# A change to a kernel

A Trainium2 kernel in Tile. Each change is traced through the code before it is run; then its result is given, and at the end why.

## The inputs

From the reference program:

~~~python
kernel_name = 'mk_conv_preact_d2_conv_nchw128_1a9ae1'
~~~

The reference program's inputs, by name, type and shape:

~~~text
x: float32 [16, 128, 64, 64]
L0_conv_g_pos: float32 [3, 128, 128, 3, 3]
L0_conv_g_neg: float32 [3, 128, 128, 3, 3]
L0_conv_bias: float32 [128]
L0_conv_input_factor: float32 []
L0_conv_output_factor: float32 []
L1_conv_Wq: float32 [64, 128]
L1_conv_Wk: float32 [64, 128]
L1_conv_Wv: float32 [64, 128]
L1_conv_B: float32 [64, 64]
L1_conv_Wm: float32 [128, 64]
~~~

## The kernel

This version passes the check below.

~~~python
from contextlib import ExitStack
import numpy as np
import concourse.bass as bass
import concourse.tile as tile
from concourse import mybir
from concourse._compat import with_exitstack
FP = mybir.dt.float32
I32 = mybir.dt.int32
I16 = mybir.dt.int16
I8 = mybir.dt.int8
AF = mybir.ActivationFunctionType
ALU = mybir.AluOpType
AX = mybir.AxisListType
LEVELS = 127.0
VOLT = 0.6 / 127.0
LIN = float(np.float32(0.01)) * 256.0 * VOLT
CUB = LIN * 0.1 * VOLT * VOLT
QMAX = 16.0 * 256.0
EPS = 1e-5
LAST = """
    xn0 xn1 kp0 qp0 vp0 ek0 qp1 ekv0 xn2 den0 num0 kp1 g0 u0 vp1 ek1 o10 ln0 den1 ekv1 ex0 xn3 kp2
    o20 g1 o30 num1 op0 ek2 u1 vp2 xa0 o11 ln1 xb0 ex1 den2 ekv2 o21 num2 qp2 g2 o31 kp3 op1 u2 ek3
    o12 ln2 vp3 xa1 ex2 xb1 den3 ekv3 o22 num3 qp3 g3 o32 u3 op2 ln3 o13 xa2 ex3 xb2 o23 o33 op3
    xa3 xb3
"""
RECIP = float(0x7EF311C7)
RSQRT = float(0x5F3759DF)
@with_exitstack
def conv_preact_kernel(
    ctx: ExitStack,
    tc: tile.TileContext,
    x: bass.AP,
    g_pos: bass.AP,
    g_neg: bass.AP,
    bias: bass.AP,
    in_f: bass.AP,
    out_f: bass.AP,
    wq_t: bass.AP,
    wk_t: bass.AP,
    wv_t: bass.AP,
    b_t: bass.AP,
    wm_t: bass.AP,
    out: bass.AP,
):
    nc = tc.nc
    B, C, H, W = x.shape
    IC = wq_t.shape[1]
    P = 128
    HW = H * W
    N = 512
    CH = 1024
    NCH = HW // CH
    NX = 2
    GS = C // 32
    T = H // 4
    W2 = W // 2
    RW = 2 * (W2 + 1)
    const = ctx.enter_context(tc.tile_pool(name="const", bufs=1))
    xpool = ctx.enter_context(tc.tile_pool(name="xp", bufs=NX))
    x2pool = ctx.enter_context(tc.tile_pool(name="x2", bufs=4))
    small = ctx.enter_context(tc.tile_pool(name="small", bufs=2))
    one = ctx.enter_context(tc.tile_pool(name="one", bufs=1))
    work = ctx.enter_context(tc.tile_pool(name="work", bufs=2))
    spool = ctx.enter_context(tc.tile_pool(name="sp", bufs=2))
    dpool = ctx.enter_context(tc.tile_pool(name="dp", bufs=4))
    ps = ctx.enter_context(tc.tile_pool(name="ps", bufs=1, space=bass.MemoryType.PSUM))
    ps_z = ctx.enter_context(tc.tile_pool(name="ps_z", bufs=2, space=bass.MemoryType.PSUM))
    nc.scalar.preload_act_table_set("natural_log_exp_and_others")
    def load(pool, b, q, nm, eng):
        t = pool.tile([P, CH], FP, tag="x", name=f"{nm}_{b}_{q}")
        eng.dma_start(t, x[b].rearrange("c h w -> c (h w)")[:, bass.ts(q, CH)])
        return t
    v = const.tile([P, 2, T, RW], FP, name="v")
    cd = const.tile([P, 4, T, 2 * W2], FP, name="cd")
    cs = const.tile([P, 4, T * W2], FP, name="cs")
    cq = const.tile([P, 4, T * W2], FP, name="cq")
    gmat = const.tile([P, T, 4, RW], FP, name="gmat")
    emat = const.tile([P, T, 2, RW], FP, name="emat")
    f = const.tile([P, 38, RW], FP, name="f")
    xfirst = [load(xpool, 0, 0, "xi", nc.sync), load(xpool, 0, 1, "xi", nc.scalar)]
    scratch = gmat.rearrange("p a b c -> p (a b c)")
    for q, eng in ((2, nc.sync), (3, nc.scalar)):
        t = scratch[:, (q - 2) * CH : (q - 1) * CH]
        eng.dma_start(t, x[0].rearrange("c h w -> c (h w)")[:, bass.ts(q, CH)])
        xfirst.append(t)
    inf = const.tile([P, 1], FP, name="inf")
    nc.gpsimd.dma_start(inf, in_f.partition_broadcast(P))
    ofs = const.tile([P, 1], FP, name="ofs")
    nc.gpsimd.dma_start(ofs, out_f.partition_broadcast(P))
    bias_sb = const.tile([P, 1], FP, name="bias_sb")
    nc.gpsimd.dma_start(bias_sb, bias)
    grp = const.tile([P, C // GS, GS], FP, name="grp")
    nc.gpsimd.memset(grp, 1.0 / GS)
    nc.gpsimd.affine_select(
        out=grp, in_=grp, compare_op=ALU.is_ge, fill=0.0, base=0,
        pattern=[[-GS, C // GS], [0, GS]], channel_multiplier=1,
    )
    nc.gpsimd.affine_select(
        out=grp, in_=grp, compare_op=ALU.is_ge, fill=0.0, base=GS - 1,
        pattern=[[GS, C // GS], [0, GS]], channel_multiplier=-1,
    )
    grp2 = grp.rearrange("p a b -> p (a b)")
    magic = const.tile([P, 1], FP, name="magic")
    nc.gpsimd.memset(magic, RECIP)
    ns = []
    for k in range(2):
        n = const.tile([P, 16, RW], I16, name=f"n_{k}")
        nc.gpsimd.memset(n, 0.0)
        ns.append(n)
    us, ud = [], []
    loaded = []
    def load_weights(i, g, gn):
        nc.sync.dma_start(g, g_pos[:, i].rearrange("c y x o -> c (y x) o"))
        (nc.scalar if i == 0 else nc.sync).dma_start(gn, g_neg[:, i].rearrange("c y x o -> c (y x) o"))
        loaded.append((g, gn))
    def weights(i):
        for _ in weight_steps(i):
            pass
    def weight_steps(i):
        g, gn = loaded[i]
        (nc.gpsimd if i == 0 else nc.vector).tensor_tensor(g, g, gn, ALU.subtract)
        u = const.tile([P, 4, 4, C], FP, name=f"us_{i}")
        w = const.tile([P, 2, 3, C], FP, name=f"ud_{i}")
        g0, g1, g2 = (g.rearrange("p (y x) o -> p x y o", x=3)[:, k] for k in range(3))
        r = gn.rearrange("p (x y) o -> p x y o", x=3)
        nc.scalar.activation(r[:, 1], g1, AF.Copy, scale=-1.0 / 6.0)
        yield
        nc.vector.tensor_tensor(r[:, 0], g0, g2, ALU.add)
        nc.vector.scalar_tensor_tensor(u[:, 0, 0:3], r[:, 0], -1.0 / 6.0, r[:, 1], ALU.mult, ALU.add)
        nc.vector.scalar_tensor_tensor(u[:, 1, 0:3], r[:, 0], -1.0 / 6.0, r[:, 1], ALU.mult, ALU.subtract)
        yield
        nc.vector.scalar_tensor_tensor(r[:, 2], g2, 4.0, g0, ALU.mult, ALU.add)
        nc.scalar.activation(r[:, 0], g1, AF.Copy, scale=1.0 / 12.0)
        nc.vector.scalar_tensor_tensor(u[:, 2, 0:3], r[:, 2], 1.0 / 24.0, r[:, 0], ALU.mult, ALU.add)
        nc.vector.scalar_tensor_tensor(u[:, 3, 0:3], r[:, 2], 1.0 / 24.0, r[:, 0], ALU.mult, ALU.subtract)
        nc.scalar.activation(w[:, 0], g0, AF.Copy, scale=0.25)
        nc.scalar.activation(w[:, 1], g2, AF.Copy)
        yield
        flat = lambda a: a.rearrange("p a o -> p (a o)")
        e = flat(g)[:, 0 : 4 * C].rearrange("p (a o) -> p a o", o=C)
        h = flat(g)[:, 4 * C : 8 * C].rearrange("p (a o) -> p a o", o=C)
        nc.vector.tensor_tensor(e, u[:, :, 0], u[:, :, 2], ALU.add)
        nc.scalar.activation(h, u[:, :, 1], AF.Copy, scale=0.5)
        nc.scalar.activation(u[:, :, 3], u[:, :, 2], AF.Copy, scale=-1.0)
        nc.vector.scalar_tensor_tensor(u[:, :, 1], e, 0.5, h, ALU.mult, ALU.add)
        nc.vector.scalar_tensor_tensor(u[:, :, 2], e, 0.5, h, ALU.mult, ALU.subtract)
        us.append(u)
        ud.append(w)
        yield
    def layer1_weights():
        w3 = const.tile([P, 3, IC], FP, name="w3")
        for k, src in enumerate((wq_t, wk_t, wv_t)):
            nc.scalar.dma_start(w3[:, k], src)
        wm = const.tile([P, C], FP, name="wm")
        braw = const.tile([P, IC], FP, name="braw")
        for h in range(2):
            nc.scalar.dma_start(wm[h * IC : (h + 1) * IC, :], wm_t)
            nc.scalar.dma_start(braw[h * IC : (h + 1) * IC, :], b_t)
        eb = const.tile([P, P], FP, name="eb")
        nc.gpsimd.memset(eb, 0.0)
        for h in range(2):
            r = slice(h * IC, (h + 1) * IC)
            nc.scalar.activation(eb[r, r], braw[r, :], AF.Exp)
        return w3[:, 0], w3[:, 1], w3[:, 2], wm, eb
    def group_norm(mean, ms, nm, factor=None, add=None, fill=lambda: None):
        sm = lambda k: small.tile([P, 1], FP, tag=k, name=k + nm)
        if add is not None:
            mb = sm("mb")
            nc.vector.tensor_tensor(mb, mean, add, ALU.add)
            mean = mb
        pm = ps_z.tile([P, N], FP, tag="z", name=f"pm{nm}")
        nc.tensor.matmul(pm[:, 0:1], grp2, mean, start=True, stop=True)
        fill()
        m = sm("m")
        nc.vector.tensor_copy(m, pm[:, 0:1])
        d = sm("d")
        nc.vector.tensor_tensor(d, mean, m, ALU.subtract)
        sq = sm("sq")
        nc.vector.scalar_tensor_tensor(sq, d, d, ms, ALU.mult, ALU.add)
        pv = ps_z.tile([P, N], FP, tag="z", name=f"pv{nm}")
        nc.tensor.matmul(pv[:, 0:1], grp2, sq, start=True, stop=True)
        fill()
        var = sm("v")
        nc.vector.tensor_scalar(var, pv[:, 0:1], EPS, None, ALU.add)
        y = sm("y")
        nc.vector.tensor_scalar(y.bitcast(I32), var.bitcast(I32), -0.5, RSQRT, ALU.mult, ALU.add)
        t = sm("t")
        s = sm("s")
        for k in range(3):
            nc.vector.scalar_tensor_tensor(t, y, y, var, ALU.mult, ALU.mult)
            nc.vector.tensor_scalar(t, t, -0.5, 1.5, ALU.mult, ALU.add)
            if k < 2:
                nc.vector.tensor_tensor(y, y, t, ALU.mult)
            elif factor is None:
                nc.vector.tensor_tensor(s, y, t, ALU.mult)
            else:
                nc.vector.scalar_tensor_tensor(s, y, t, factor, ALU.mult, ALU.mult)
        nb = sm("nb")
        if add is None:
            nc.vector.scalar_tensor_tensor(nb, m, -1.0, s, ALU.mult, ALU.mult)
        else:
            nc.vector.scalar_tensor_tensor(nb, add, m, s, ALU.subtract, ALU.mult)
        return s, nb
    class Input:
        def __init__(self, b):
            self.b = b
            self.st = small.tile([P, 2 * NCH, 6], FP, tag="stx", name=f"stx_{b}")
        def chunk(self, q, nm):
            return xfirst[q] if self.b == 0 else load(xpool, self.b, q, nm, nc.sync)
        def stats(self, q):
            t = self.chunk(q, "xi")
            for k in range(2):
                nc.vector.bn_stats(self.st[:, 2 * q + k, :], t[:, bass.ts(k, N)])
        def norm(self, fill=lambda: None):
            self.mv = small.tile([P, 2], FP, tag="mvx", name=f"mvx_{self.b}", bufs=3)
            nc.vector.bn_aggr(self.mv, self.st.rearrange("p a b -> p (a b)"))
            self.s, self.nb = group_norm(self.mv[:, 0:1], self.mv[:, 1:2], f"x_{self.b}", inf, fill=fill)
        def quantize(self, q, n, vector=False):
            t = self.chunk(q, "xj")
            if vector:
                for c in range(2):
                    nc.vector.tensor_scalar(
                        n[:, :, c * (W2 + 1) : c * (W2 + 1) + W2],
                        t.rearrange("p (r w c) -> p c r w", r=16, c=2)[:, c],
                        self.s, self.nb, ALU.mult, ALU.add,
                    )
            else:
                nc.scalar.activation(
                    n.rearrange("p r (c w) -> p r c w", c=2)[:, :, :, 0:W2],
                    t.rearrange("p (r w c) -> p r c w", r=16, c=2),
                    AF.Identity, bias=self.nb, scale=self.s,
                )
        def clip(self, q, n):
            n = n.rearrange("p r w -> p (r w)")
            nc.vector.tensor_scalar(n, n, LEVELS, -LEVELS, ALU.min, ALU.max)
        def square(self, q, n):
            if q == 0:
                nc.vector.memset(f[:, 0], 0.0)
            if q == 2:
                nc.scalar.activation(f[:, 0:5], f[:, 28:33], AF.Copy)
            if q == 3:
                nc.vector.memset(f[:, 37], 0.0)
            nc.scalar.activation(
                self.rows(q), n.rearrange("p r w -> p (r w)"), AF.Square, scale=float(np.sqrt(CUB))
            )
        def rows(self, q):
            r0 = (1, 17, 5, 21)[q]
            return f[:, r0 : r0 + 16].rearrange("p r w -> p (r w)")
        def value(self, q, n):
            fq = self.rows(q)
            nc.vector.scalar_tensor_tensor(fq, fq, LIN, n.rearrange("p r w -> p (r w)"), ALU.add, ALU.mult)
        def dac(self, q):
            n = ns[q % 2]
            self.quantize(q, n)
            self.clip(q, n)
            self.square(q, n)
            self.value(q, n)
        def span(self, k):
            t0, t1 = ((0, 7), (7, 16))[k]
            n = 4 * (t1 - t0)
            return slice(t0, t1), f[:, 2 : 2 + n], f[:, 0:n]
        def g_rows(self, k):
            t, hi, lo = self.span(k)
            nc.vector.tensor_tensor(
                gmat[:, t].rearrange("p t r w -> p (t r w)"),
                hi.rearrange("p r w -> p (r w)"), lo.rearrange("p r w -> p (r w)"), ALU.subtract,
            )
        def e_rows(self, k):
            t, hi, lo = self.span(k)
            tiles = lambda a: a.rearrange("p (t r) w -> p t r w", r=4)[:, :, 1:3]
            nc.vector.scalar_tensor_tensor(emat[:, t], tiles(lo), -4.0, tiles(hi), ALU.mult, ALU.add)
        def differences(self, k):
            self.g_rows(k)
            self.e_rows(k)
        def point(self, i, o):
            g, e = gmat, emat
            a, k, c = {
                0: (g[:, :, 0], -4.0, g[:, :, 2]),
                1: (e[:, :, 0], 1.0, e[:, :, 1]),
                2: (e[:, :, 0], -1.0, e[:, :, 1]),
                3: (g[:, :, 1], 2.0, g[:, :, 2]),
                4: (g[:, :, 1], -2.0, g[:, :, 2]),
                5: (g[:, :, 1], -4.0, g[:, :, 3]),
            }[i]
            nc.vector.scalar_tensor_tensor(o, a, k, c, ALU.mult, ALU.add)
        def pair(self, i):
            z = f[:, 0 : 2 * T]
            self.point(i + 1, z[:, T : 2 * T])
            self.point(i, z[:, 0:T])
            return self.columns(slice(i - 1, i + 1), z)
        def columns(self, k, z):
            ev, od = z[:, :, 0:W2], z[:, :, W2 + 1 : 2 * W2 + 1]
            flat = lambda a: a[:, k].rearrange("p i (t w) -> p (i t) w", w=W2)
            nc.vector.tensor_tensor(flat(cs), od, ev, ALU.add)
            nc.vector.tensor_tensor(flat(cq), od, ev, ALU.subtract)
            return nc.vector.tensor_tensor(
                cd[:, k].rearrange("p i t w -> p (i t) w"),
                z[:, :, 0 : 2 * W2], z[:, :, 1 : 2 * W2 + 1], ALU.subtract,
            )
    D = (W2, 0, W2 + 1, 1)
    def mm(o, w, r, start, stop):
        nc.tensor.matmul(
            o if len(r.shape) == 2 else o.rearrange("p (t w) -> p t w", w=W2), w, r,
            start=start, stop=stop, skip_group_check=True,
        )
    px = ps.tile([P, 4, N], FP, name="px")
    py = ps.tile([P, 2, N], FP, name="py")
    class Block:
        def __init__(self, b, i):
            self.b, self.i = b, i
            self.nm = f"{b}_{i}"
            self.sum, self.dif, self.ys = [None, None], [None, None], [None, None]
        def product(self, c, k, w, src, start=False, stop=False):
            i = self.pts[k]
            mm(px[:, 2 * c + k], us[self.i][:, i - 1, w], src(i - 1), start, stop)
        def first(self, h):
            self.pts = ((2, 1), (4, 3))[h]
            for k in range(2):
                self.product(0, k, 1, lambda i: cs[:, i], True, True)
            self.m1 = dpool.tile([P, 2, N], FP, tag="d", name=f"m1_{self.nm}_{h}")
            nc.scalar.activation(self.m1, px[:, 0:2], AF.Copy)
        def second(self):
            for k in range(2):
                self.product(0, k, 2, lambda i: cq[:, i], False, True)
            nc.scalar.activation(px[:, 2:4], px[:, 0:2], AF.Copy, scale=-1.0)
        def others(self, h):
            for k in range(2):
                self.product(0, k, 0, lambda i: cd[:, i, :, W2 : 2 * W2], False, True)
            for k in range(2):
                self.product(1, k, 3, lambda i: cd[:, i, :, 0:W2], False, True)
            s = spool.tile([P, 2, 2, N], FP, tag="s", name=f"s_{self.nm}_{h}")
            nc.scalar.activation(s[:, :, 0], px[:, 0:2], AF.Copy)
            nc.vector.scalar_tensor_tensor(s[:, :, 1], self.m1, 2.0, px[:, 2:4], ALU.mult, ALU.add)
            d = self.m1
            nc.vector.tensor_tensor(d, s[:, 1], s[:, 0], ALU.subtract)
            nc.vector.tensor_tensor(s[:, 1], s[:, 1], s[:, 0], ALU.add)
            self.sum[h], self.dif[h] = s[:, 1], d
        def rows(self, part):
            if self.i == 0:
                return self.acc[:, :, 1:3] if part == 0 else self.acc[:, :, 0:4:3]
            t = one.tile([P, T, 2, W], I16, tag=f"y{part}", name=f"y{part}_{self.nm}")
            return t
        def row(self, y, k):
            return y[:, :, k].rearrange("p t (w c) -> p c t w", c=2)
        def start_acc(self, acc):
            if self.i == 0:
                acc = one.tile([P, T, 4, W], I16, tag="acc", name=f"acc_{self.b}")
            self.acc = acc
            return acc
        def bounds(self, y, part):
            nc.vector.tensor_scalar(y, y, QMAX, -QMAX, ALU.min, ALU.max)
            if self.i == 0:
                nc.vector.tensor_scalar(y, y, 2.0, None, ALU.mult)
            else:
                a = self.acc[:, :, 1:3] if part == 0 else self.acc[:, :, 0:4:3]
                nc.vector.tensor_tensor(a, a, y, ALU.add)
        def row_bounds(self, h):
            y, a = self.yo[:, :, h], self.acc[:, :, 3 * h]
            nc.vector.tensor_scalar(y, y, QMAX, -QMAX, ALU.min, ALU.max)
            nc.vector.tensor_tensor(a, a, y, ALU.add)
        def t3(self, a):
            return a.rearrange("p c (t w) -> p c t w", w=W2)
        def seeds(self, h, y):
            self.ys[h] = y
            if h == 0:
                nc.vector.tensor_tensor(y, self.sum[0], self.sum[1], ALU.add)
            else:
                nc.vector.scalar_tensor_tensor(y, self.dif[1], 8.0, self.dif[0], ALU.mult, ALU.add)
        def middle(self):
            y = self.rows(0)
            for k, (a, z) in enumerate(((2.0, self.dif), (4.0, self.sum))):
                o, z0, z1 = self.row(y, k), self.t3(z[0]), self.t3(z[1])
                for c in range(2):
                    nc.vector.scalar_tensor_tensor(o[:, c], z1[:, c], a, z0[:, c], ALU.mult, ALU.add)
            self.bounds(y, 0)
        def outer(self, h, c):
            for t in range(3):
                d = D[t + c]
                mm(self.ys[h][:, c], ud[self.i][:, h, t], v[:, h, :, d : d + W2], False, t == 2)
        def take(self, h):
            if h == 0:
                self.yo = self.rows(1)
            nc.scalar.activation(self.row(self.yo, h), self.t3(self.ys[h]), AF.Copy)
    class End:
        def __init__(self, b, acc, mean):
            self.b, self.acc, self.mean = b, acc, mean
            self.m = 2 * NCH if b == B - 1 else NCH
            self.sums = small.tile([P, 2, self.m], FP, tag="sums", name=f"sums_{b}")
            self.nc = self.sm("negc")
            self.x2 = []
        def sm(self, k, n=1):
            return small.tile([P, n], FP, tag=k, name=f"{k}_{self.b}")
        def square(self, q, a, k):
            junk = work.tile([P, CH], I8, tag="junk", name=f"junk_{self.b}_{k}")
            if len(a.shape) == 2:
                o = junk
            else:
                n = a.shape[1] * a.shape[2] * a.shape[3]
                o = junk[:, 0:n].rearrange("p (t r w) -> p t r w", t=a.shape[1], r=a.shape[2])
            nc.scalar.activation(o, a, AF.Square, bias=self.nc, accum_out=self.sums[:, 1, k : k + 1])
        def chunk(self, q):
            t = x2pool.tile([P, CH], FP, tag="x", name=f"x2_{self.b}_{q}")
            self.x2.append(t)
            a = self.acc[:, 4 * q : 4 * q + 4].rearrange("p t r w -> p (t r w)")
            nc.scalar.activation(t, a, AF.Copy, scale=ofs, accum_out=self.sums[:, 0, q : q + 1])
            nc.gpsimd.dma_start(
                t, x[self.b].rearrange("c h w -> c (h w)")[:, bass.ts(q, CH)], accum_op=ALU.add
            )
            if q == 0:
                nc.vector.scalar_tensor_tensor(
                    self.nc, self.sums[:, 0, 0:1], -1.0 / CH, self.mean, ALU.mult, ALU.subtract
                )
        def load(self):
            self.x2 = [load(x2pool, self.b, q, "xr", nc.sync) for q in range(NCH)]
        def part(self, q, r, k):
            a = self.acc[:, 4 * q : 4 * q + 4, r]
            t = self.x2[q].rearrange("p (t r w) -> p t r w", t=4, r=4)[:, :, r]
            nc.vector.scalar_tensor_tensor(
                t, a, ofs, t, ALU.mult, ALU.add, accum_out=self.sums[:, 0, k : k + 1]
            )
            if k == 0:
                nc.vector.tensor_scalar(self.nc, self.sums[:, 0, 0:1], -1.0 / (CH * 3 // 4), None, ALU.mult)
            self.square(q, t, k)
        def norm(self):
            tot = self.sm("tot", 2)
            nc.vector.tensor_reduce(tot, self.sums, AX.X, ALU.add)
            nc.vector.tensor_scalar(tot, tot, 1.0 / HW, None, ALU.mult)
            if self.b < B - 1:
                nc.vector.tensor_tensor(tot[:, 0:1], tot[:, 0:1], self.mean, ALU.add)
            d = self.sm("dc")
            nc.vector.tensor_tensor(d, tot[:, 0:1], self.nc, ALU.add)
            neg = self.sm("neg")
            nc.vector.scalar_tensor_tensor(neg, d, d, tot[:, 1:2], ALU.mult, ALU.subtract)
            ms = self.sm("ms")
            nc.vector.tensor_scalar(ms, neg, -1.0, None, ALU.mult)
            return group_norm(tot[:, 0:1], ms, f"y_{self.b}", add=bias_sb)
    class Pair:
        def __init__(self, b, p, x2, s, nb):
            self.b, self.p, self.x2, self.s, self.nb = b, p, x2[p], s, nb
        def ps(self, nm):
            return ps_z.tile([P, N], FP, tag="z", name=f"{nm}_{self.b}_{self.p}")
        def sb(self, nm):
            return one.tile([P, N], FP, tag=nm, name=f"{nm}_{self.b}_{self.p}")
        def two(self):
            t = one.tile([P, 2, N], FP, tag="gu", name=f"gu_{self.b}_{self.p}")
            return t[:, 0], t[:, 1]
        def project(self, w, nm):
            t = self.ps(nm)
            for h in range(2):
                nc.tensor.matmul(
                    t[h * IC : (h + 1) * IC, :], w, self.xn[:, bass.ts(h, N)], start=True, stop=True
                )
            return t
        def norm(self):
            self.xn = one.tile([P, CH], FP, tag="xn", name=f"xn_{self.b}_{self.p}")
            nc.scalar.activation(self.xn, self.x2, AF.Identity, bias=self.nb, scale=self.s)
        def keys(self):
            kp = self.project(wk, "kp")
            vq = self.project(wv, "vp")
            self.ek = self.sb("ek")
            nc.scalar.activation(self.ek, kp, AF.Exp)
            self.ekv = self.sb("ekv")
            nc.vector.tensor_tensor(self.ekv, self.ek, vq, ALU.mult)
        def sums(self):
            den = self.ps("den")
            nc.tensor.matmul(den, eb, self.ek, start=True, stop=True)
            num = self.ps("num")
            nc.tensor.matmul(num, eb, self.ekv, start=True, stop=True)
            g, u = self.two()
            nc.scalar.activation(g.bitcast(I32), den.bitcast(I32), AF.Identity, bias=magic, scale=-1.0)
            nc.vector.tensor_tensor(u, g, den, ALU.mult)
            nc.scalar.activation(u, u, AF.Ln)
            nc.scalar.activation(u, u, AF.Exp, scale=-1.0)
            self.o = self.sb("o")
            nc.vector.tensor_tensor(self.o, g, num, ALU.mult)
            nc.vector.tensor_tensor(self.o, self.o, u, ALU.mult)
        def query(self, nxt):
            qp = self.project(wq, "qp")
            nc.vector.tensor_tensor(self.o, self.o, qp, ALU.mult)
            if nxt is not None:
                nxt.norm()
        def result(self):
            b, p = self.b, self.p
            t = one.tile([P, CH], FP, tag="gu", name=f"r_{b}_{p}")
            for h in range(2):
                op = self.ps(f"op{h}")
                r = slice(h * IC, (h + 1) * IC)
                nc.tensor.matmul(op, wm[r, :], self.o[r, :], start=True, stop=True)
                nc.scalar.activation(t[:, bass.ts(h, N)], op, AF.Identity, bias=bias_sb)
            nc.gpsimd.dma_start(self.x2, t, accum_op=ALU.add)
            nc.sync.dma_start(out[b].rearrange("c h w -> c (h w)")[:, bass.ts(p, CH)], self.x2)
    class LastPair(Pair):
        def __init__(self, b, p, x2, s, nb, z):
            super().__init__(b, p, x2, s, nb)
            self.z, self.q = z, py[:, p % 2]
            t = spool.tile([P, 4, N], FP, tag="s", name=f"t_{b}_{p}")
            self.eks, self.ekvs, self.gs, self.us = (t[:, k] for k in range(4))
            self.os = dpool.tile([P, 2, N], FP, tag="d", name=f"o_{b}_{p}")[:, 0]
            self.x = cd[:, p].rearrange("p t w -> p (t w)")
        def two_halves(self, o, w):
            for h in range(2):
                nc.tensor.matmul(o[h * IC : (h + 1) * IC, :], w, self.x[:, bass.ts(h, N)], start=True, stop=True)
        def xn(self):
            nc.scalar.activation(self.x, self.x2, AF.Identity, bias=self.nb, scale=self.s)
        def kp(self):
            self.two_halves(px[:, 0], wk)
        def vp(self):
            self.two_halves(px[:, 1], wv)
        def qp(self):
            self.two_halves(self.q, wq)
        def ek(self):
            nc.scalar.activation(self.eks, px[:, 0], AF.Exp)
        def ekv(self):
            nc.vector.tensor_tensor(self.ekvs, self.eks, px[:, 1], ALU.mult)
        def den(self):
            nc.tensor.matmul(self.z[0], eb, self.eks, start=True, stop=True)
        def num(self):
            nc.tensor.matmul(self.z[1], eb, self.ekvs, start=True, stop=True)
        def g(self):
            nc.scalar.activation(
                self.gs.bitcast(I32), self.z[0].bitcast(I32), AF.Identity, bias=magic, scale=-1.0
            )
        def u(self):
            nc.vector.tensor_tensor(self.us, self.gs, self.z[0], ALU.mult)
        def ln(self):
            nc.scalar.activation(self.us, self.us, AF.Ln)
        def ex(self):
            nc.scalar.activation(self.us, self.us, AF.Exp, scale=-1.0)
        def o1(self):
            nc.vector.tensor_tensor(self.os, self.gs, self.z[1], ALU.mult)
        def o2(self):
            nc.vector.tensor_tensor(self.os, self.os, self.us, ALU.mult)
        def o3(self):
            nc.vector.tensor_tensor(self.os, self.os, self.q, ALU.mult)
        def op(self):
            for h in range(2):
                r = slice(h * IC, (h + 1) * IC)
                nc.tensor.matmul(px[:, 2 + h], wm[r, :], self.os[r, :], start=True, stop=True)
        def add(self, h):
            p = self.p
            xj = self.x2[:, bass.ts(h, N)]
            nc.vector.scalar_tensor_tensor(xj, px[:, 2 + h], bias_sb, xj, ALU.add, ALU.add)
            nc.sync.dma_start(
                out[self.b].rearrange("c h w -> c (h w)")[:, p * CH + h * N : p * CH + (h + 1) * N], xj
            )
        def xa(self):
            self.add(0)
        def xb(self):
            self.add(1)
    def layer1_last(b, x2, s, nb):
        z = [ps_z.tile([P, N], FP, tag="z", name=f"z_{k}_last") for k in range(2)]
        pairs = {}
        with tc.manual_schedule(
            engines={mybir.EngineType.PE, mybir.EngineType.DVE, mybir.EngineType.Activation}
        ):
            for e in LAST.split():
                k, p = e[:-1], int(e[-1])
                if p not in pairs:
                    pairs[p] = LastPair(b, p, x2, s, nb, z)
                getattr(pairs[p], k)()
    def layer1_steps(b, x2, s, nb):
        pairs = [Pair(b, p, x2, s, nb) for p in range(NCH)]
        pairs[0].norm()
        for p, pair in enumerate(pairs):
            yield pair.keys
            yield pair.sums
            yield lambda: pair.query(pairs[p + 1] if p + 1 < NCH else None)
            yield pair.result
    wtile = lambda p, nm: p.tile([P, 9, C], FP, tag="s" if p is spool else "x", name=nm)
    load_weights(0, wtile(spool, "g_0"), wtile(spool, "gn_0"))
    wq, wk, wv, wm, eb = layer1_weights()
    for i in (1, 2):
        load_weights(i, wtile(x2pool, f"g_{i}"), wtile(x2pool, f"gn_{i}"))
    zero = dpool.tile([P, 2, N], FP, tag="d", name="zero")
    nc.gpsimd.memset(zero, 0.0)
    for o in (px[:, 2], px[:, 3], py[:, 0], py[:, 1]):
        nc.tensor.matmul(o, grp2, zero[:, 0], start=True, stop=True)
    cur = Input(0)
    nq = ns + [one.tile([P, 16, RW], I16, tag=f"y{k}", name=f"n_{2 + k}") for k in range(2)]
    for n in nq[2:]:
        nc.gpsimd.memset(n, 0.0)
    with tc.manual_schedule(engines={mybir.EngineType.DVE, mybir.EngineType.Activation}):
        w = weight_steps(0)
        for q in range(NCH):
            cur.stats(q)
        next(w)
        nc.vector.tensor_scalar(inf, inf, LEVELS, None, ALU.mult)
        cur.norm(lambda: next(w))
        cur.quantize(0, nq[0])
        cur.quantize(1, nq[1], vector=True)
        cur.clip(1, nq[1])
        cur.clip(0, nq[0])
        cur.square(1, nq[1])
        cur.square(0, nq[0])
        cur.quantize(2, nq[2])
        cur.quantize(3, nq[3])
        cur.value(1, nq[1])
        cur.value(0, nq[0])
        cur.clip(2, nq[2])
        cur.differences(0)
        cur.clip(3, nq[3])
        cur.square(2, nq[2])
        cur.square(3, nq[3])
        next(w)
        cur.value(2, nq[2])
        cur.value(3, nq[3])
        cur.e_rows(1)
        z = [spool.tile([P, T, RW], FP, tag="s", name=f"z_{k}") for k in range(2)]
        for k in (1, 0):
            cur.point(1 + k, z[k])
            cur.columns(slice(k, k + 1), z[k])
        cur.g_rows(1)
        last = cur.pair(3)
        nc.vector.tensor_scalar(ofs, ofs, 1.0 / 128.0, None, ALU.mult)
    cur.point(0, v[:, 0])
    cur.point(5, v[:, 1])
    steps = iter(())
    def step():
        f_ = next(steps, None)
        if f_ is not None:
            f_()
    prev = None
    accs, means = {}, {}
    nxt = None
    end = None
    for c in range(B + 1):
        if c == B:
            end = End(c - 1, accs[c - 1], None)
            end.load()
        for i in range(3):
            for h in range(2):
                k = 2 * i + h
                blk = None
                if c < B:
                    if h == 0:
                        cblk = Block(c, i)
                        accs[c] = cblk.start_acc(accs.get(c))
                    blk = cblk
                    blk.first(h)
                if prev is not None:
                    if c < B or h == 0:
                        prev.seeds(h, py)
                    if c == B and h == 0:
                        prev.seeds(1, px[:, 2:4])
                    if h == 0:
                        prev.middle()
                step()
                if prev is not None:
                    prev.outer(h, 0)
                if blk is not None:
                    blk.second()
                if prev is not None:
                    prev.outer(h, 1)
                    prev.take(h)
                    if h == 1 and c < B:
                        prev.bounds(prev.yo, 1)
                step()
                if c == B - 1 and k > 1:
                    step()
                if blk is not None:
                    blk.others(h)
                step()
                if c == 0 and k < 2:
                    with tc.issue_after(last.ins):
                        weights(k + 1)
                if 0 < c < B and k < 2:
                    cur.point(5 * k, v[:, k])
                if c + 1 < B:
                    if k == 0:
                        nxt = Input(c + 1)
                        with tc.issue_after(last.ins):
                            nxt.stats(0)
                            nxt.stats(1)
                    elif k == 1:
                        with tc.issue_after(last.ins):
                            nxt.stats(2)
                            nxt.stats(3)
                        nxt.norm()
                        means[c + 1] = nxt.mv[:, 0:1]
                    elif k == 2:
                        nxt.dac(0)
                        nxt.dac(1)
                    elif k == 3:
                        nxt.differences(0)
                        nxt.dac(2)
                        nxt.dac(3)
                    elif k == 4:
                        nxt.differences(1)
                        nxt.pair(1)
                    else:
                        nxt.pair(3)
                        cur = nxt
                if c == 0 and k == 0:
                    means[0] = cur.mv[:, 0:1]
                if c == B and k < 2:
                    prev.row_bounds(k)
                    for q in range(NCH):
                        end.part(q, slice(0, 3) if k == 0 else slice(3, 4), q + NCH * k)
                    if k == 1:
                        layer1_last(c - 1, end.x2, *end.norm())
                elif k == 1 and c > 0:
                    end = End(c - 1, accs.pop(c - 1), means.pop(c - 1))
                    for q in range(NCH):
                        end.chunk(q)
                    for q in range(NCH):
                        end.square(q, end.x2[q], q)
                    steps = layer1_steps(c - 1, end.x2, *end.norm())
                if h == 1:
                    prev = blk
                if c == B and k == 1:
                    break
def kernel(**inputs):
    import concourse.bacc as _bacc
    from concourse.bass_utils import run_bass_kernel_spmd as _run
    a = {n: np.asarray(v) for n, v in inputs.items()}
    laid = {
        "x": a["x"],
        "g_pos": a["L0_conv_g_pos"].transpose(2, 0, 3, 4, 1),
        "g_neg": a["L0_conv_g_neg"].transpose(2, 0, 3, 4, 1),
        "bias": a["L0_conv_bias"].reshape(-1, 1),
        "in_f": a["L0_conv_input_factor"].reshape(1, 1),
        "out_f": a["L0_conv_output_factor"].reshape(1, 1),
        "wq_t": a["L1_conv_Wq"].T,
        "wk_t": a["L1_conv_Wk"].T,
        "wv_t": a["L1_conv_Wv"].T,
        "b_t": a["L1_conv_B"].T,
        "wm_t": a["L1_conv_Wm"].T,
    }
    nc = _bacc.Bacc("TRN2", target_bir_lowering=False, num_devices=1)
    arrays, args = {}, []
    for name, v in laid.items():
        v = np.ascontiguousarray(v)
        arrays[f"in_{name}_dram"] = v
        args.append(
            nc.dram_tensor(f"in_{name}_dram", v.shape, mybir.dt.from_np(v.dtype), kind="ExternalInput").ap()
        )
    args.append(nc.dram_tensor("out_0_dram", laid["x"].shape, FP, kind="ExternalOutput").ap())
    with tile.TileContext(nc) as tc:
        conv_preact_kernel(tc, *args)
    r = _run(nc, [arrays], core_ids=[0])
    return r.results[0]["out_0_dram"]
~~~

## The check

Each version is built for the chip and then run in the instruction-level simulator with its race detector on. The run must end, and the outputs must be finite and agree with the reference within bounds. A version can fail by a data race, a semaphore race, a deadlock, NaN or inf, wrong values, a read of memory that it has not written, or a refusal by the build. The simulator fills memory that was never written with NaN and refuses most reads of bytes that still belong to an earlier tile. Tile gives a tile its slot at its first write; tiles of one tag take their slots in the order in which the code first writes them, while other ready work may be reordered; a deadlock over slots is found when the kernel is built.

## Change 1, to the kernel above

~~~diff
--- before.py
+++ after.py
@@ -18,10 +18,10 @@
 QMAX = 16.0 * 256.0
 EPS = 1e-5
 LAST = """
-    xn0 xn1 kp0 qp0 vp0 ek0 qp1 ekv0 xn2 den0 num0 kp1 g0 u0 vp1 ek1 o10 ln0 den1 ekv1 ex0 xn3 kp2
-    o20 g1 o30 num1 op0 ek2 u1 vp2 xa0 o11 ln1 xb0 ex1 den2 ekv2 o21 num2 qp2 g2 o31 kp3 op1 u2 ek3
-    o12 ln2 vp3 xa1 ex2 xb1 den3 ekv3 o22 num3 qp3 g3 o32 u3 op2 ln3 o13 xa2 ex3 xb2 o23 o33 op3
-    xa3 xb3
+    xn0 xn1 kp0 ek0 vp0 kp1 xn2 den0 ekv0 num0 ek1 vp1 g0 u0 den1 kp2 qp0 g1 ln0 ek2 ekv1 o10 u1
+    num1 vp2 o11 ex0 ln1 den2 ekv2 ex1 g2 o20 o21 o30 qp1 num2 xn3 u2 op0 o31 ln2 xb0 vp3 op1 o12
+    ex2 xa0 kp3 qp2 ek3 den3 xb1 o22 ekv3 num3 o32 op2 xa1 g3 u3 o13 ln3 xb2 ex3 o23 qp3 o33 op3 xa2
+    xb3 xa3
 """
 RECIP = float(0x7EF311C7)
 RSQRT = float(0x5F3759DF)
@@ -287,12 +287,16 @@
             z = f[:, 0 : 2 * T]
             self.point(i + 1, z[:, T : 2 * T])
             self.point(i, z[:, 0:T])
-            return self.columns(slice(i - 1, i + 1), z)
-        def columns(self, k, z):
+            self.column_sums(slice(i - 1, i + 1), z)
+            return self.column_differences(slice(i - 1, i + 1), z)
+        def flat(self, a, k):
+            return a[:, k].rearrange("p i (t w) -> p (i t) w", w=W2)
+        def column_sums(self, k, z):
             ev, od = z[:, :, 0:W2], z[:, :, W2 + 1 : 2 * W2 + 1]
-            flat = lambda a: a[:, k].rearrange("p i (t w) -> p (i t) w", w=W2)
-            nc.vector.tensor_tensor(flat(cs), od, ev, ALU.add)
-            nc.vector.tensor_tensor(flat(cq), od, ev, ALU.subtract)
+            nc.vector.tensor_tensor(self.flat(cs, k), od, ev, ALU.add)
+        def column_differences(self, k, z):
+            ev, od = z[:, :, 0:W2], z[:, :, W2 + 1 : 2 * W2 + 1]
+            nc.vector.tensor_tensor(self.flat(cq, k), od, ev, ALU.subtract)
             return nc.vector.tensor_tensor(
                 cd[:, k].rearrange("p i t w -> p (i t) w"),
                 z[:, :, 0 : 2 * W2], z[:, :, 1 : 2 * W2 + 1], ALU.subtract,
@@ -608,7 +612,9 @@
         z = [spool.tile([P, T, RW], FP, tag="s", name=f"z_{k}") for k in range(2)]
         for k in (1, 0):
             cur.point(1 + k, z[k])
-            cur.columns(slice(k, k + 1), z[k])
+            cur.column_sums(slice(k, k + 1), z[k])
+        for k in (1, 0):
+            cur.column_differences(slice(k, k + 1), z[k])
         cur.g_rows(1)
         last = cur.pair(3)
         nc.vector.tensor_scalar(ofs, ofs, 1.0 / 128.0, None, ALU.mult)
~~~

### Trace

**Step 1. The diff in order.**
- Hunk 1: the string `LAST` is replaced. It sets the trace order of the final pass over PE, DVE and Activation. It touches `px[0..3]`, `py[0..1]`, `z[0..1]`, `cd[:, p]`, the `t_b_p` tiles (pool `spool`, tag "s", bufs=2) and the `o_b_p` tiles (`dpool`, tag "d", bufs=4).
- Hunk 2: `columns` splits into `column_sums` (writes `cs`) and `column_differences` (writes `cq`, `cd`), with `flat` now a method. `pair` calls both.
- Hunk 3: the prologue calls `column_sums` for k=1,0, then `column_differences` for k=1,0, on `z[1]` and `z[0]` (tag "s").

**Step 2. Hunk 2, names and shapes.**
`self.flat(cs, k)` gives `a[:, k].rearrange("p i (t w) -> p (i t) w", w=W2)`, as the old lambda did. `cs` and `cq` are `[P, 4, T*W2]`. With T=16 and W2=32, a slice of one index gives `[P, 16, 32]`, and a slice of two gives `[P, 32, 32]`. `ev` and `od` have 16 or 32 rows to match. The return value is still the `cd` instruction, so `last.ins` works. `pair` emits the same three operations in the same order. Nothing changes there.

**Step 3. Hunk 3, the lifetimes of `z`.**
Could holding both z tiles longer exhaust tag "s"? There are two slots. The earlier holders are `g_0` and `gn_0`, whose last uses are in `weight_steps(0)`. Its four segments run at the first `next(w)`, at the two `fill()` calls in `cur.norm`, and at the `next(w)` after `cur.square(3, ...)`. All four precede the z writes. The DVE order becomes point(2,z1), sums(1), point(1,z0), sums(0), differences(1), differences(0). The two z tiles fill exactly two slots, and no third "s" tile is written in between. `point` reads `gmat`/`emat` and not `f`, and `cur.g_rows(1)` and `pair(3)` still come afterwards. `cq` and `cd` are complete before any matmul traced later reads them. This hunk closes.

**Step 4. The new `LAST`, first part, for operands.**
Trace: `xn0 xn1 kp0 ek0 vp0 kp1 xn2 den0 ekv0 num0 ek1 vp1 g0 u0 den1 kp2 qp0 g1 ln0 ek2 ekv1 o10 u1 num1 vp2 o11 ex0 ...`
- `px[0]`: kp0, ek0, kp1, ek1, kp2, ek2. Each read comes before the next write.
- `px[1]`: vp0, ekv0, vp1, ekv1, vp2. Also right.
- `z[0]`: den0, then g0 and u0, then den1, then g1 and u1, then den2. Right.
- `z[1]`: num0, o10, num1, o11, num2. Right.
- `py`: qp0 is read by o30 and qp1 by o31; qp2 comes after o30 and qp3 after o31. Right.

**Step 5. The slots of tag "s" in the last pass.**
`LastPair.__init__` makes `t = spool.tile([P, 4, N], FP, tag="s", ...)`, which holds `eks, ekvs, gs, us` as one tile. The first write of each is `ek`: `nc.scalar.activation(self.eks, px[:, 0], AF.Exp)`. The last access of each is `o2`, which reads `us`, after `ex`, which rewrites `us`.
- ek0 takes one slot for t_0, and ek1 takes the other for t_1.
- ek2 needs a slot for t_2. One comes free only when t_0 or t_1 has had its last access.
- t_0 is released after o20: `nc.vector.tensor_tensor(self.os, self.os, self.us, ALU.mult)`. o20 needs `us` as left by ex0.

**Step 6. Can o20 run before ek2?**
The Activation entries in the new string run `ek0 xn2 ek1 g0 g1 ln0 ek2 ex0 ln1 ex1 g2`. So ex0, an Activation instruction, stands behind ek2, and `tc.manual_schedule` names `mybir.EngineType.Activation`, so the written order is kept on that engine. ek2 waits for t_0's slot, the slot waits for o20, o20 waits for ex0, and ex0 is queued behind ek2. That is a cycle.
Could t_1's slot serve instead? t_1 is last accessed by o21, which needs ex1, and ex1 is also behind ek2 on Activation. No slot can come free.
DVE has the same knot: ekv2 reads `eks` of pair 2 and is written ahead of o20 and o21.

**Step 7. Does the old string avoid this?**
The old order is `... ex0 xn3 kp2 o20 g1 o30 num1 op0 ek2`, with o20 ahead of ek2. For pair 3 it is `ex1 ... o21 ... ek3`. In both, the older tile is finished before the third is written, so two slots were enough. The new string moves ek2 ahead of ex0 and o20, while `spool` stays at `bufs=2`. For pair 3 the new order has o21 ahead of ek3, so only ek2 is at fault.

**Step 8. The rest of the string: the outputs in `px[2]` and `px[3]`.**
`op` writes both banks: `nc.tensor.matmul(px[:, 2 + h], ...)` for h=0 and 1. `xa` reads bank 2 and `xb` reads bank 3. The new order is `op0 o31 ln2 xb0 vp3 op1 o12 ex2 xa0`. xb0 precedes op1, but xa0 follows it. Dependencies follow the trace order, so xa0 would add pair 1's half to pair 0's rows. Likewise `op2 xa1` puts xa1 after op2. `op2 ... xb2 ... op3 xa2` repeats it: xa2 reads what op3 left. These are finite wrong values for three half-chunks, certain if the kernel could run.

**Step 9. The `os` tiles.**
The `dpool` tag "d" has four slots and there are four `o` tiles. The earlier `m1` tiles are read by `seeds` and `middle`, which are traced before the last pass. No new cycle arises here.

**Step 10. Weighing.**
Hunks 2 and 3 are harmless. `LAST` brings two faults. The slot cycle ek2 → o20 → ex0 → ek2 stands in the written order itself and is met when the kernel is scheduled at build. The overwrite of `px[2]` before xa0, xa1 and xa2 would give wrong values, but only in a kernel that was built and run. The forecast is a deadlock over the slots of tag "s". Wrong values are the fallback if the order on Activation and on DVE were loosened.

Verdict before the run: it deadlocks (chance of passing: 2 in 100).

### Result

The version deadlocked.

~~~text
DeadlockException: Deadlock detected!
Tile t_15_2_7636 (needed by I-7654, InstActivation from kernel.py::516) is waiting for a slot of tag 's' of pool 'sp' (bufs=2); all of that tag's slots are held by t_15_0_7623, t_15_1_7626.
If the tiles on a line above must be live at the same time, raise bufs= for their tag or give some of them another tag.
  line 744, in kernel: with tile.TileContext(nc) as tc:
~~~

## Trying a fix

Step 6 found this fault: t_15_2_7636 is pair 2's tile, first written by `ek2` as I-7654, and t_15_0_7623 and t_15_1_7626 hold both slots of tag 's'. Idle `cs`, `cq` and `gmat` can supply the space; step 8's three late `xa` entries must precede the next `op`.

~~~diff
--- before.py
+++ after.py
@@ -20,6 +20,6 @@
 LAST = """
     xn0 xn1 kp0 ek0 vp0 kp1 xn2 den0 ekv0 num0 ek1 vp1 g0 u0 den1 kp2 qp0 g1 ln0 ek2 ekv1 o10 u1
-    num1 vp2 o11 ex0 ln1 den2 ekv2 ex1 g2 o20 o21 o30 qp1 num2 xn3 u2 op0 o31 ln2 xb0 vp3 op1 o12
-    ex2 xa0 kp3 qp2 ek3 den3 xb1 o22 ekv3 num3 o32 op2 xa1 g3 u3 o13 ln3 xb2 ex3 o23 qp3 o33 op3 xa2
+    num1 vp2 o11 ex0 ln1 den2 ekv2 ex1 g2 o20 o21 o30 qp1 num2 xn3 u2 op0 o31 ln2 xb0 vp3 xa0 op1 o12
+    ex2 kp3 qp2 ek3 den3 xb1 o22 ekv3 num3 o32 xa1 op2 g3 u3 o13 ln3 xb2 ex3 o23 qp3 o33 xa2 op3
     xb3 xa3
 """
@@ -498,6 +498,7 @@
             super().__init__(b, p, x2, s, nb)
             self.z, self.q = z, py[:, p % 2]
-            t = spool.tile([P, 4, N], FP, tag="s", name=f"t_{b}_{p}")
-            self.eks, self.ekvs, self.gs, self.us = (t[:, k] for k in range(4))
+            self.eks, self.ekvs = cs[:, p], cq[:, p]
+            self.gs = scratch[:, p * N : (p + 1) * N]
+            self.us = scratch[:, (NCH + p) * N : (NCH + p + 1) * N]
             self.os = dpool.tile([P, 2, N], FP, tag="d", name=f"o_{b}_{p}")[:, 0]
             self.x = cd[:, p].rearrange("p t w -> p (t w)")
~~~

The last pass now takes no slot of tag 's', so `ek2` waits for no release. Four pairs fill the four rows of `cs` and `cq` and 4096 of the 4224 columns of `gmat`, whose values are dead by then, and no SBUF is added. Each `xa` now reads its bank before the next `op`. The remaining risk is a dependency on the reused views or an unseen wait over the `d` slots; both look small. Chance of passing: 88 in 100.

The patched version passed the check.

The run confirms that the slot cycle is gone and that the build ends with correct outputs; it was not run on a chip. The patch cures the fault: no buffer of the last pass needs a slot of tag "s". It keeps the split column functions and most of the new order, giving up only the late places of `xa0`, `xa1` and `xa2`. No run tested the buffer hunk or the `LAST` hunk alone.

## Why change 1 failed

A tile's first write must not wait for a slot that only work queued behind that write can free. Change 1 broke this at `ek2`, through `bufs=2` together with the written order that `tc.manual_schedule` keeps on Activation. Before the change, `o20` stood ahead of `ek2` and `o21` ahead of `ek3`, so two slots were enough.

On a chip. The build stops while the instructions are being ordered, so no program exists and nothing reaches a chip.

The trace in hindsight. The forecast of the verdict was right. Step 6 decided it, after step 5 had counted the two slots. The patched version keeps the split column functions and passes, which supports steps 2 and 3. The second fault, of step 8, follows from the code, but no run showed it. The patched version does not have it: `xa0`, `xa1` and `xa2` each precede the next pair's `op`.

To carry over. When a hand-written order under `tc.manual_schedule` is permuted, count for each tag how many tiles are live at each first write. Where all slots are held, check that the last use of at least one holder stands neither behind that write nor behind work that needs it, and depends on nothing queued behind either. Check each reused PSUM bank the same way: every read before the next pair's write.
